# A change to a kernel

A Trainium2 kernel in Tile for eight cores. Each change is traced through the code before it is run; then its result is given, and at the end why.

## The inputs

From the reference program:

~~~python
kernel_name = 'mk_vit_tower_d1_tok_img1024_r4_9b05f6'
~~~

The reference program's inputs, by name, type and shape, before any split over the cores:

~~~text
x: bfloat16 [32, 3, 96, 96]
L0_tok_W: bfloat16 [256, 768]
L0_tok_b: bfloat16 [256]
L0_tok_cls_token: bfloat16 [1, 1, 256]
L0_tok_pos_embedding: bfloat16 [1, 37, 256]
L0_attn_Wq: bfloat16 [256, 256]
L0_attn_bq: bfloat16 [256]
L0_attn_Wk: bfloat16 [256, 256]
L0_attn_bk: bfloat16 [256]
L0_attn_Wv: bfloat16 [256, 256]
L0_attn_bv: bfloat16 [256]
L0_attn_Wo: bfloat16 [256, 256]
L0_attn_bo: bfloat16 [256]
L0_attn_gamma: bfloat16 [256]
L0_attn_beta: bfloat16 [256]
L0_ffn_switch_w: bfloat16 [256, 8]
L0_ffn_switch_b: bfloat16 [8]
L0_ffn_w1: bfloat16 [8, 256, 1024]
L0_ffn_b1: bfloat16 [8, 1024]
L0_ffn_w2: bfloat16 [8, 1024, 256]
L0_ffn_b2: bfloat16 [8, 256]
~~~

## The kernel

This version passes the check below.

~~~python
import contextlib
import numpy as np
from concourse import mybir
import concourse.bass as bass
from concourse.libnrt import PhysicalAddress, get_dma_mask_from_physical, logical_to_physical_core_id
BF = mybir.dt.bfloat16
F16 = mybir.dt.float16
F32 = mybir.dt.float32
AL = mybir.AluOpType
AF = mybir.ActivationFunctionType
AX = mybir.AxisListType
NEG = -1e30
CAP = 64
LIM = 64
def input_shard_spec():
    return {"x": (("core_a", "core_b", "hbm"), None, None, None)}
def _consts():
    import ml_dtypes
    cols = {}
    parts = []
    off = 0
    def add(name, a):
        nonlocal off
        full = np.zeros((128, a.shape[1]), np.float32)
        full[: a.shape[0]] = a
        cols[name] = (off, 128, a.shape[1])
        parts.append(full)
        off += a.shape[1]
    p = np.arange(128)
    sel = np.zeros((128, 128))
    for c in range(128):
        t = c % 64
        if t < 37:
            sel[t, c] = 1
            sel[37, c] = 1 if t > 0 else 0
            sel[38, c] = 1 if t == 0 else 0
        else:
            sel[39, c] = 1
    add("sel", sel)
    t = np.arange(37)
    mask = np.zeros((40, 37))
    mask[:37] = np.where(t[None, :] > t[:, None], NEG, 0.0)
    mask[39] = 1.0
    add("mask", mask)
    pads = [q for q in range(128) if q % 64 >= 37]
    negI = np.where((p[:, None] % 64) == t[None, :], -1.0, 0.0)
    blk = ((p[:, None] // 64) == (p[None, :] // 64)) * ((p[:, None] % 64) < 37) * 1.0
    for q, k in zip(pads, range(1, 37)):
        negI[q] = np.where(k > t, NEG, 0.0)
        blk[q] = (p % 64) == k
    add("negI", negI)
    add("blk", blk)
    add("hmask", ((p[:, None] // 16) == np.arange(8)[None, :]) * 1.0)
    add("iota8", np.where((p[:, None] % 64) < 37, np.arange(8)[None, :], -1.0))
    add("tri", (p[:, None] < p[None, :]) * 1.0)
    add("off8", np.tile(np.arange(8)[None, :] * 256.0, (128, 1)))
    add("offr", np.stack([np.arange(8) * 256.0, np.ones(8)]))
    return np.concatenate(parts, 1).astype(ml_dtypes.bfloat16), cols
def kernel(tc, ins, outs):
    nc = tc.nc
    out = outs[0]
    x = ins["x"]
    carr, cidx = _consts()
    cdram = nc.inline_tensor(carr, name="kconsts")
    NS = 8 * CAP
    with contextlib.ExitStack() as st:
        sb = st.enter_context(tc.sbuf_pool(name="sb", bufs=1))
        ps = st.enter_context(tc.psum_pool(name="ps", bufs=7))
        fps = st.enter_context(tc.psum_pool(name="fps", bufs=1))
        def pst(shape, dt=F32):
            n = int(np.prod(shape[1:]))
            t = ps.tile([128, 2048 // (4 if dt == F32 else 2)], dt, name="bank", tag="bank")
            v = t[:, 0:n]
            if len(shape) == 3:
                v = v.rearrange("p (a b) -> p a b", b=shape[2])
            elif len(shape) == 4:
                v = v.rearrange("p (a b c) -> p a b c", b=shape[2], c=shape[3])
            return v
        xa = sb.tile([72, 1536], BF, name="xa")
        nc.sync.dma_start(out=xa[:], in_=x.rearrange("b c (hp ph) w -> (b c hp) (ph w)", ph=16))
        wT = sb.tile([128, 6, 256], BF, name="wT")
        nc.scalar.dma_start_transpose(out=wT[:], in_=ins["L0_tok_W"][:, :])
        nc.scalar.preload_act_table_set("natural_log_exp_and_others")
        cst = sb.tile([128, carr.shape[1]], BF, name="cst")
        nc.sync.dma_start(out=cst[:], in_=cdram[:, :])
        def C(name):
            o, r, w = cidx[name]
            return cst[0:r, o: o + w]
        identt = sb.tile([128, 128], BF, name="identt")
        nc.gpsimd.memset(identt[:], 1.0)
        nc.gpsimd.affine_select(out=identt[:], in_=identt[:], compare_op=AL.is_equal, fill=0.0,
                                base=0, pattern=[[-1, 128]], channel_multiplier=1)
        ident = identt[:]
        pos = sb.tile([128, 256], BF, name="pos")
        nc.vector.memset(pos[:].bitcast(mybir.dt.uint32), 0)
        zt = sb.tile([128, 512], BF, name="zt")
        nc.vector.memset(zt[:].bitcast(mybir.dt.uint32), 0)
        rows = sb.tile([128, 5, 256], BF, name="rows")
        nc.vector.memset(rows[:].rearrange("p a b -> p (a b)").bitcast(mybir.dt.uint32), 0)
        swb = sb.tile([128, 8], BF, name="swb")
        nc.vector.memset(swb[:], 0.0)
        nc.sync.dma_start(out=pos[0:37, :], in_=ins["L0_tok_pos_embedding"][0])
        nc.sync.dma_start(out=pos[37:38, :], in_=ins["L0_tok_b"][:].unsqueeze(0))
        nc.sync.dma_start(out=pos[38:39, :], in_=ins["L0_tok_cls_token"][0])
        wk = sb.tile([128, 2, 256], BF, name="wk")
        wq = sb.tile([128, 2, 256], BF, name="wq")
        wv = sb.tile([128, 2, 256], BF, name="wv")
        wo = sb.tile([128, 2, 256], BF, name="wo")
        for t, n in ((wk, "Wk"), (wq, "Wq"), (wv, "Wv"), (wo, "Wo")):
            nc.sync.dma_start(out=t[:], in_=ins["L0_attn_" + n].rearrange("(a p) k -> p a k", p=128))
        bnat = sb.tile([4, 128], BF, name="bnat")
        b1n = sb.tile([64, 128], BF, name="b1n")
        nc.gpsimd.dma_start(out=bnat[0:2, :], in_=ins["L0_attn_bq"].rearrange("(a p) -> a p", p=128))
        nc.gpsimd.dma_start(out=bnat[2:4, :], in_=ins["L0_attn_bk"].rearrange("(a p) -> a p", p=128))
        swt = sb.tile([128, 2, 8], BF, name="swt")
        nc.scalar.dma_start(out=swt[:], in_=ins["L0_ffn_switch_w"].rearrange("(a p) k -> p a k", p=128))
        for i, (n, eng) in enumerate((("bv", nc.gpsimd), ("gamma", nc.sync), ("beta", nc.sync), ("bo", nc.sync))):
            eng.dma_start(out=rows[0:1, i, :], in_=ins["L0_attn_" + n][:].unsqueeze(0))
        nc.sync.dma_start(out=b1n[:], in_=ins["L0_ffn_b1"].rearrange("e (a p) -> (e a) p", p=128))
        b2 = sb.tile([128, 4, 256], BF, name="b2")
        last_small = nc.gpsimd.dma_start(out=swb[0:1, :], in_=ins["L0_ffn_switch_b"][:].unsqueeze(0))
        w1a = sb.tile([128, 8, 2, 1024], BF, name="w1a")
        w2a = sb.tile([128, 8, 8, 256], BF, name="w2a")
        w1 = []
        w2 = []
        nw = 0
        for t, n in ((w1a, "w1"), (w2a, "w2")):
            for e in range(8):
                d = nc.sync.dma_start(out=t[:, e], in_=ins["L0_ffn_" + n][e].rearrange("(a p) f -> p a f", p=128))
                nw += 1
                if nw == 8:
                    for j in range(2):
                        nc.sync.dma_start(out=b2[64 * j: 64 * j + 64], in_=ins["L0_ffn_b2"].rearrange("(k j) d -> j k d", j=2)[j].partition_broadcast(64))
                if nw == 1:
                    tc.add_manual_dep(d.ins, last_small.ins.name, mybir.DependencyInfo(
                        mybir.DependencyClass.Sync, mybir.DependencyReason.DATA), reason="bulk weights after the small loads")
        for e in range(8):
            w1.append(w1a[:, e])
            w2.append(w2a[:, e])
        epst = sb.tile([128, 1], F32, name="epst")
        nc.vector.memset(epst[:], 1e-5)
        ones = sb.tile([128, 128], BF, name="ones")
        nc.vector.memset(ones[:], 1.0)
        bosh = sb.tile([128, 8], BF, name="bosh")
        bosr = sb.tile([128, 8], BF, name="bosr")
        nc.gpsimd.memset(bosr[:], 0.0)
        xT = sb.tile([128, 6, 4, 64], BF, name="xT")
        nc.vector.memset(xT[:].rearrange("p a b c -> p (a b c)").bitcast(mybir.dt.uint32), 0)
        va = sb.tile([128, 2, 16, 17], BF, name="va")
        nc.gpsimd.memset(va[:], 1.0)
        pT = [[sb.tile([128, 296 + 32], BF, name=f"pT{g}{c}") for c in range(2)] for g in range(2)]
        for g in range(2):
            for c in range(2):
                nc.gpsimd.memset(pT[g][c][:, 296:], 1.0)
        qT = sb.tile([128, 2, 4, 64], BF, name="qT")
        nc.gpsimd.memset(qT[:], 0.0)
        iot = sb.tile([128, NS], F16, name="iot")
        ioti = sb.tile([128, NS], mybir.dt.int32, name="ioti")
        nc.gpsimd.iota(ioti[:], pattern=[[256, 8], [1, CAP]], base=1, channel_multiplier=0)
        nc.gpsimd.tensor_copy(iot[:], ioti[:])
        every = sb.tile([128, 7, 512], BF, name="every")
        hmx = sb.tile([128, 8, 74], BF, name="hmx")
        nc.gpsimd.tensor_copy(hmx[:], C("hmask").unsqueeze(2).to_broadcast((128, 8, 74)))
        nIx = sb.tile([128, 37, 8], BF, name="nIx")
        nc.gpsimd.tensor_copy(nIx[:], C("negI").unsqueeze(2).to_broadcast((128, 37, 8)))
        fbank = fps.tile([128, 512], F32, name="fbank")
        def fill(n, w=512):
            for _ in range(n):
                nc.tensor.matmul(fbank[:, 0:w], zt[:, 0:128], zt[:, 0:w], start=True, stop=True)
        def gate(n, w=256):
            for _ in range(2 * n):
                nc.tensor.matmul(fbank[:, 0:w], zt[:, 0:128], h2[:, 0, 0:w], start=True, stop=True)
        st.enter_context(tc.manual_schedule(engines={
            mybir.EngineType.PE, mybir.EngineType.DVE, mybir.EngineType.Activation}))
        fill(6)
        xav = xa[:].rearrange("p (h ph wp pw) -> p h ph wp pw", h=2, ph=8, wp=6)
        xap = sb.tile([72, 2, 6, 8, 16], BF, name="xap")
        for h in range(2):
            nc.vector.tensor_copy(xap[:, h], xav[:, h].rearrange("p ph wp pw -> p wp ph pw"))
        xps = []
        for h in range(2):
            p = pst([128, 3, 4, 36])
            pv = p.rearrange("p c b (hp wp) -> p b c hp wp", wp=6)
            for wp in range(6):
                nc.tensor.matmul(pv[:, :, :, :, wp], xap[:, h, wp].rearrange("p a b -> p (a b)"), ident[0:72, 0:72], start=True, stop=True)
            xps.append(p)
        fill(1)
        xTv = xT[:].rearrange("p (c h) b t -> p h c b t", h=2)
        nc.scalar.copy(xTv[:, 0, :, :, 1:37], xps[0])
        nc.vector.tensor_copy(xTv[:, 1, :, :, 1:37], xps[1])
        LN = {}
        def rstd(mv, name):
            ln = sb.tile([128, 1], F32, name=name + "ln")
            nc.scalar.activation(ln[:], mv[:, 1:2], AF.Ln, bias=epst[:, 0:1])
            LN[name] = ln
            rs = sb.tile([128, 1], F32, name=name + "rs")
            nc.scalar.activation(rs[:], ln[:], AF.Exp, scale=-0.5)
            return rs
        def stats(src, name):
            s6 = sb.tile([128, 6], F32, name=name + "s6")
            nc.vector.bn_stats(s6[:], src)
            mv = sb.tile([128, 2], F32, name=name + "mv")
            nc.vector.bn_aggr(mv[:], s6[:])
            return mv, rstd(mv, name)
        hb = sb.tile([128, 2, 256], F32, name="hb")
        hs = [sb.tile([128, 256], F32, name=f"hs{g}") for g in range(2)]
        xnT = sb.tile([128, 2, 256], BF, name="xnT")
        h2 = sb.tile([128, 2, 256], BF, name="h2")
        h2T = sb.tile([128, 2, 256], BF, name="h2T")
        xn2 = sb.tile([128, 2, 256], BF, name="xn2")
        onehot = sb.tile([128, 2, 8], BF, name="onehot")
        prob = sb.tile([128, 2], F32, name="prob")
        kb = sb.tile([128, 2, 8, 4, 64], BF, name="kb")
        nc.gpsimd.memset(kb[:].rearrange("p c h i t -> p (c h i) t")[:, :, 37:64], 0.0)
        kT = sb.tile([128, 2, 148], BF, name="kT")
        gb = sb.tile([128, 512], F32, name="gb")
        swbb = sb.tile([128, 8], F32, name="swbb")
        bcol = sb.tile([128, 4], F32, name="bcol")
        b1c = sb.tile([128, 64], F32, name="b1c")
        bq4 = sb.tile([128, 2], F32, name="bq4")
        wo2 = sb.tile([128, 2, 2, 256], BF, name="wo2")
        swc = sb.tile([128, 2, 2, 8], BF, name="swc")
        G = [dict(), dict()]
        def embed(g):
            G[g]["h"] = pst([128, 256])
            for k in range(6):
                nc.tensor.matmul(G[g]["h"], xT[:, k, 2 * g: 2 * g + 2, :].rearrange("p a b -> p (a b)"),
                                 wT[:, k, :], start=(k == 0), stop=False)
            nc.tensor.matmul(G[g]["h"], C("sel"), pos[:], start=False, stop=True)
        def apply1(g):
            mv, rs = G[g]["st"]
            xn = sb.tile([128, 256], BF, name=f"xn{g}")
            nc.vector.tensor_scalar(xn[:], G[g]["h"], mv[:, 0:1], rs[:, 0:1], AL.subtract, AL.mult)
            G[g]["xn"] = xn
        def xt(src, dst, eng=None):
            q = pst([128, 2, 128], BF)
            for c in range(2):
                nc.tensor.transpose(q[:, c, :], src[:, c * 128: c * 128 + 128], ident)
            if eng is None:
                nc.scalar.copy(dst, q)
            else:
                eng.tensor_copy(dst, q)
        def cmp(k, g):
            return xnT[:, k, g * 128: g * 128 + 128].rearrange("p (i t) -> p i t", t=64)[:, :, 0:37]
        def proj(g):
            for n, w in (("K", wk), ("Q", wq)):
                p = pst([128, 2, 74])
                for c in range(2):
                    for k in range(2):
                        nc.tensor.matmul(p[:, c, :], w[:, k, c * 128: c * 128 + 128], cmp(k, g), start=(k == 0), stop=(k == 1))
                G[g][n] = p
        def kev(g):
            for c in range(2):
                nc.scalar.activation(kT[:, c, g * 74: g * 74 + 74], G[g]["K"][:, c, :], AF.Identity, bias=bcol[:, 2 + c: 3 + c])
        def qev(g, c):
            nc.vector.tensor_scalar(qT[:, c, 2 * g: 2 * g + 2, 0:37], G[g]["Q"][:, c, :].rearrange("p (i t) -> p i t", t=37),
                                    0.25, bq4[:, c: c + 1], AL.mult, AL.add)
        def kbld(g, c):
            kk = kT[:, c, g * 74: g * 74 + 74].rearrange("p (i t) -> p i t", t=37)
            hm = hmx[:].rearrange("p h (i t) -> p h i t", t=37)
            n = 6 - 2 * g
            nc.vector.tensor_tensor(kb[:, c, 0:n, 2 * g: 2 * g + 2, 0:37], kk.unsqueeze(1).to_broadcast((128, n, 2, 37)), hm[:, 0:n], AL.mult)
            return nc.gpsimd.tensor_tensor(kb[:, c, n:8, 2 * g: 2 * g + 2, 0:37], kk.unsqueeze(1).to_broadcast((128, 8 - n, 2, 37)), hm[:, n:8], AL.mult)
        def vproj(g):
            p = pst([128, 256])
            for k in range(2):
                nc.tensor.matmul(p, xnT[:, k, g * 128: g * 128 + 128], wv[:, k, :], start=(k == 0), stop=False)
            nc.tensor.matmul(p, ones[:], rows[:, 0, :], start=False, stop=True)
            nc.scalar.copy(va[:, g, :, 0:16], p.rearrange("p (h d) -> p h d", d=16))
        def scores(g, c):
            S = pst([128, 8, 37])
            nc.tensor.matmul(S, C("sel"), C("mask").unsqueeze(1).to_broadcast((128, 8, 37)), start=True, stop=False)
            for j in range(2):
                nc.tensor.matmul(S[64 * j: 64 * j + 64], qT[:, c, 2 * g + j, :], kb[:, c, :, 2 * g + j, 0:37], start=False, stop=True)
            G[g]["S", c] = S
        def scoresT(g, c):
            T = pst([128, 8, 37])
            for h in range(8):
                for j in range(2):
                    nc.tensor.matmul(T[64 * j: 64 * j + 64, h, :], kb[:, c, h, 2 * g + j, :], qT[:, c, 2 * g + j, 0:37], start=(h == 0), stop=False)
            G[g]["T", c] = T
        def smax(g, c):
            m = sb.tile([128, 8], BF, name=f"m{g}{c}")
            nc.vector.tensor_reduce(m[:], G[g]["S", c], AX.X, AL.max)
            D = sb.tile([128, 37, 8], BF, name=f"D{g}{c}")
            nc.vector.tensor_tensor(D[:], m[:].unsqueeze(1).to_broadcast((128, 37, 8)), nIx[:], AL.mult)
            G[g]["D", c] = D
        def sexp(g, c):
            T = G[g]["T", c]
            nc.tensor.matmul(T, C("blk"), G[g]["D", c][:].rearrange("p t h -> p h t"), start=False, stop=True)
            nc.scalar.activation(pT[g][c][:, 0:296], T.rearrange("p a b -> p (a b)"), AF.Exp)
        def pv(g, c):
            if c == 0:
                G[g]["O"] = pst([128, 16, 17])
            O = G[g]["O"]
            for h in range(8):
                hh = c * 8 + h
                for j in range(2):
                    nc.tensor.matmul(O[64 * j: 64 * j + 64, hh, :], pT[g][c][64 * j: 64 * j + 37, h * 37: h * 37 + 64],
                                     va[64 * j: 64 * j + 37, g, hh, :], start=True, stop=True)
        def onorm(g):
            O = G[g]["O"]
            ri = sb.tile([128, 16], F32, name=f"ri{g}")
            nc.vector.reciprocal(ri[:], O[:, :, 16])
            on = sb.tile([128, 16, 16], BF, name=f"on{g}")
            nc.vector.tensor_tensor(on[:], O[:, :, 0:16], ri[:].unsqueeze(2).to_broadcast((128, 16, 16)), AL.mult)
            G[g]["on"] = on
        def oprojT(g):
            q = pst([128, 2, 128], BF)
            for c in range(2):
                nc.tensor.transpose(q[:, c, :], G[g]["on"][:].rearrange("p a b -> p (a b)")[:, c * 128: c * 128 + 128], ident)
            return q
        def oprojC(g, q):
            oT = sb.tile([128, 2, 128], BF, name=f"oT{g}")
            nc.scalar.copy(oT[:], q)
            G[g]["oT"] = oT
        def oproj(g, eng=None):
            oT = sb.tile([128, 2, 128], BF, name=f"oT{g}")
            xt(G[g]["on"][:].rearrange("p a b -> p (a b)"), oT[:], eng)
            G[g]["oT"] = oT
        def wproj(g, i):
            y = pst([128, 256])
            nc.tensor.matmul(y, ones[:], rows[:, 3 + i, :], start=True, stop=False)
            for c in range(2):
                nc.tensor.matmul(y, G[g]["oT"][:, c, :], wo2[:, c, i, :], start=False, stop=(c == 1))
            G[g]["y", i] = y
        def uproj(g):
            u = pst([128, 8])
            nc.tensor.matmul(u, ones[:], bosr[:], start=True, stop=False)
            for c in range(2):
                for i in range(2):
                    nc.tensor.matmul(u, G[g]["oT"][:, c, :], wshl[:, i, c, :], start=False, stop=(c + i == 2))
            G[g]["u"] = u
        yrs = sb.tile([128, 2], F32, name="yrs")
        yln = sb.tile([128, 2], F32, name="yln")
        ysq = sb.tile([128, 2], F32, name="ysq")
        mvt = sb.tile([128, 2, 2], F32, name="mvt")
        mvb = sb.tile([128, 2, 2], F32, name="mvb")
        vbe = sb.tile([128, 2], F32, name="vbe")
        nmb = sb.tile([128, 2], F32, name="nmb")
        hbc = sb.tile([128, 2, 256], F32, name="hbc")
        cov = sb.tile([128, 2], F32, name="cov")
        qq = sb.tile([128, 2], F32, name="qq")
        ln3 = sb.tile([128, 2], F32, name="ln3")
        rs3 = sb.tile([128, 2], F32, name="rs3")
        mean2 = sb.tile([128, 2], F32, name="mean2")
        nb3 = sb.tile([128, 2], F32, name="nb3")
        ub = sb.tile([128, 2, 8], F32, name="ub")
        uv = sb.tile([128, 2, 8], F32, name="uv")
        def one(t, g):
            return t[:, g: g + 1]
        def hbstat(g):
            s6 = sb.tile([128, 6], F32, name=f"hbs6{g}")
            nc.vector.bn_stats(s6[:], hb[:, g, :])
            G[g]["hs6"] = s6
        def hbder():
            for g in range(2):
                nc.vector.bn_aggr(mvb[:, g, :], G[g]["hs6"][:])
            nc.vector.tensor_scalar(nmb[:], mvb[:, :, 0], -2.0 / 256, None, AL.mult)
            nc.vector.tensor_scalar(vbe[:], mvb[:, :, 1], 1e-5, None, AL.add)
        def hbcen(g):
            nc.scalar.activation(hbc[:, g, :], hb[:, g, :], AF.Identity, bias=nmb[:, g: g + 1], scale=2.0 / 256)
        def ysum(g):
            yj = sb.tile([128, 256], F32, name=f"yj{g}")
            nc.scalar.activation(yj[:], G[g]["y", 0], AF.Square, accum_out=one(ysq, g))
        def ylog(g):
            nc.scalar.activation(one(yln, g), one(ysq, g), AF.Ln, bias=epst[:, 0:1], scale=1.0 / 256)
        def yexp(g):
            nc.scalar.activation(one(yrs, g), one(yln, g), AF.Exp, scale=-0.5)
        def tstat(g):
            s6 = sb.tile([128, 6], F32, name=f"ts6{g}")
            nc.vector.bn_stats(s6[:], G[g]["y", 1])
            G[g]["s6"] = s6
        def tcov(g):
            tj = sb.tile([128, 256], F32, name=f"tj{g}")
            nc.vector.scalar_tensor_tensor(tj[:], G[g]["y", 1], 1.0, hbc[:, g, :], AL.mult, AL.mult, accum_out=one(cov, g))
        def taggr(g):
            nc.vector.bn_aggr(mvt[:, g, :], G[g]["s6"][:])
        def varq(g):
            (nc.vector if g else nc.gpsimd).tensor_scalar(one(qq, g), mvt[:, g, 1:2], one(yrs, g), one(cov, g), AL.mult, AL.add)
        def log3(g):
            nc.scalar.activation(one(ln3, g), one(qq, g), AF.Ln, bias=one(vbe, g), scale=one(yrs, g))
        def exp3(g):
            nc.scalar.activation(one(rs3, g), one(ln3, g), AF.Exp, scale=-0.5)
        def meanh(g):
            nc.gpsimd.tensor_scalar(one(mean2, g), mvt[:, g, 0:1], one(yrs, g), mvb[:, g, 0:1], AL.mult, AL.add)
        def uvec(g):
            nc.vector.scalar_tensor_tensor(uv[:, g, :], G[g]["u"], one(yrs, g), ub[:, g, :], AL.mult, AL.add)
        def resid(g):
            nc.vector.scalar_tensor_tensor(h2[:, g, :], G[g]["y", 1], one(yrs, g), hb[:, g, :], AL.mult, AL.add)
        def nbias(g):
            nc.gpsimd.tensor_scalar(one(nb3, g), one(mean2, g), -1.0, one(rs3, g), AL.mult, AL.mult)
        def apply3(g):
            nc.scalar.activation(xn2[:, g, :], h2[:, g, :], AF.Identity, bias=one(nb3, g), scale=one(rs3, g))
        def routeL(g):
            L = sb.tile([128, 8], F32, name=f"L{g}")
            nc.vector.scalar_tensor_tensor(L[:], uv[:, g, :], one(rs3, g), swbb[:], AL.mult, AL.add)
            G[g]["L"] = L
        def routeM(g):
            m8 = sb.tile([128, 8], F32, name=f"m8{g}")
            nc.vector.max(m8[:], G[g]["L"][:])
            G[g]["m8"] = m8
        def routeI(g):
            mi = sb.tile([128, 8], mybir.dt.uint32, name=f"mi{g}")
            nc.vector.max_index(mi[:], G[g]["m8"][:], G[g]["L"][:])
            G[g]["mi"] = mi
        def routeO(g):
            nc.vector.tensor_tensor(onehot[:, g, :], C("iota8"), G[g]["mi"][:, 0:1].to_broadcast((128, 8)), AL.is_equal)
        def rprob(g):
            nm = sb.tile([128, 1], F32, name=f"nm{g}")
            nc.gpsimd.tensor_scalar(nm[:], G[g]["m8"][:, 0:1], -1.0, None, AL.mult)
            ex = sb.tile([128, 8], F32, name=f"ex{g}")
            G[g]["ex"] = ex
            se = sb.tile([128, 1], F32, name=f"se{g}")
            nc.scalar.activation(ex[:], G[g]["L"][:], AF.Exp, bias=nm[:, 0:1], accum_out=se[:, 0:1])
            G[g]["se"] = se
        def rprob2(g):
            nc.vector.reciprocal(prob[:, g: g + 1], G[g]["se"][:])
            if g == 0:
                nc.gpsimd.tensor_scalar(h2p[:], h2[:, 0, :], G[0]["se"][:, 0:1], None, AL.mult)
        slot = sb.tile([128, 2], F32, name="slot")
        tmp = sb.tile([128, 2, 8], F32, name="tmp")
        Sel = sb.tile([128, 2, NS], BF, name="Sel")
        xsT = sb.tile([128, 2, NS], BF, name="xsT")
        h2p = sb.tile([128, 256], BF, name="h2p")
        H = NS // 2
        def rankmm(g):
            R = pst([128, 8])
            G[g]["R"] = R
            nc.tensor.matmul(R, ones[:], C("offr"), start=True, stop=False)
            nc.tensor.matmul(R, C("tri"), onehot[:, g, :], start=False, stop=(g == 0))
            if g:
                nc.tensor.matmul(R, ones[:], onehot[:, 0, :], start=False, stop=True)
        def rank2(g):
            nc.vector.scalar_tensor_tensor(tmp[:, g, :], G[g]["R"], 1.0, onehot[:, g, :], AL.mult, AL.mult, accum_out=slot[:, g: g + 1])
        CH = ((0, 128), (128, NS))
        def mksel(g, h):
            a, b = CH[h]
            nc.vector.tensor_scalar(Sel[:, g, a: b], iot[:, a: b], slot[:, g: g + 1], None, AL.is_equal)
        XS = {}
        def xsmm(g, h):
            a, b = CH[h]
            if g == 0 and h == 0:
                XS[0] = pst([128, 2, b - a])
            for k in range(2):
                if g == 0 and h:
                    XS[k + 1] = pst([128, b - a])
                nc.tensor.matmul(XS[k + 1] if h else XS[0][:, k, :], xn2[:, g, k * 128: k * 128 + 128], Sel[:, g, a: b],
                                 start=(g == 0 and h + (k == 0) > 0), stop=(g == 1 and h + k > 0))
        def xsev(h):
            a, b = CH[h]
            if h == 0:
                nc.vector.tensor_copy(xsT[:, :, a: b], XS[0])
            else:
                nc.scalar.copy(xsT[:, 0, a: b], XS[1])
                nc.vector.tensor_copy(xsT[:, 1, a: b], XS[2])
        SelT = sb.tile([128, 4, 2, 128], BF, name="SelT")
        gp = st.enter_context(tc.sbuf_pool(name="gp", bufs=3))
        Y = []
        SelTp = {}
        def selTp(ks, g):
            if not SelTp:
                SelTp[0] = pst([128, 4, 256], BF)
            for k in ks:
                nc.tensor.transpose(SelTp[0][:, k, g * 128: g * 128 + 128], Sel[:, g, k * 128: k * 128 + 128], ident)
        def selTev():
            nc.scalar.copy(SelT[:].rearrange("p a b c -> p a (b c)"), SelTp[0])
        def yh2():
            nc.tensor.matmul(Y[0], ident, h2p[:], start=True, stop=False)
        A = {}
        ring = []
        turn = [0]
        def rbank():
            i = turn[0] % 4
            turn[0] += 1
            if len(ring) < 4:
                ring.append(pst([128, 512]))
            return ring[i]
        def layer1(e):
            p = rbank().rearrange("p (f s) -> p f s", s=CAP)
            for f in range(8):
                for k in range(2):
                    nc.tensor.matmul(p[:, f, :], w1[e][:, k, f * 128: f * 128 + 128], xsT[:, k, e * CAP: e * CAP + CAP],
                                     start=(k == 0), stop=(k == 1))
            z = gp.tile([128, 8, CAP], F32, name="z", tag="z")
            nc.vector.tensor_tensor(z[:], p, b1c[:, 8 * e: 8 * e + 8].unsqueeze(2).to_broadcast((128, 8, CAP)), AL.add)
            a = gp.tile([128, 8, CAP], BF, name="a", tag="a", bufs=8)
            nc.scalar.activation(a[:], z[:], AF.Gelu_apprx_tanh)
            A[e] = a
        def layer2(k):
            p = rbank()[:, 0:256]
            for f in range(8):
                for j in range(2):
                    nc.tensor.matmul(p[64 * j: 64 * j + 64], A[2 * k + j][:, f, :], w2[2 * k + j][:, f, :], start=(f == 0), stop=(f == 7))
            yk = gp.tile([128, 256], BF, name="yk", tag="yk", bufs=4)
            nc.vector.tensor_tensor(yk[:], p, b2[:, k, :], AL.add)
            return yk
        def layer2h(k):
            yk = gp.tile([128, 256], BF, name="yk", tag="yk", bufs=4)
            for h in range(2):
                p = rbank()[:, 0:128]
                for f in range(8):
                    for j in range(2):
                        nc.tensor.matmul(p[64 * j: 64 * j + 64], A[2 * k + j][:, f, :], w2[2 * k + j][:, f, h * 128: h * 128 + 128], start=(f == 0), stop=(f == 7))
                nc.vector.tensor_tensor(yk[:, h * 128: h * 128 + 128], p, b2[:, k, h * 128: h * 128 + 128], AL.add)
            return yk
        def combine(k, yk):
            for g in range(2):
                nc.tensor.matmul(Y[g], SelT[:, k, g, :], yk[:], start=(g == 1 and k == 0), stop=False)
        def combineh(k, yk, h):
            for g in range(2):
                nc.tensor.matmul(Y[g][:, h * 128: h * 128 + 128], SelT[:, k, g, :], yk[:, h * 128: h * 128 + 128], start=False, stop=(h == 1))
        wmean = sb.tile([128, 3], F32, name="wmean")
        swf = sb.tile([128, 2, 8], F32, name="swf")
        sg = sb.tile([128, 2, 2, 8], F32, name="sg")
        sgb = sb.tile([128, 3, 2, 8], BF, name="sgb")
        gcols = sb.tile([128, 6], F32, name="gcols")
        sgc = sb.tile([128, 2, 8], F32, name="sgc")
        pbo = sb.tile([128, 2, 8], BF, name="pbo")
        sghl = sb.tile([128, 2, 2, 8], BF, name="sghl")
        wshl = sb.tile([128, 2, 2, 8], BF, name="wshl")
        bsw = sb.tile([128, 8], F32, name="bsw")
        woT = sb.tile([128, 2, 2, 128], BF, name="woT")
        std1 = sb.tile([128, 2], F32, name="std1")
        def gcol(i):
            return gcols[:, 2 * i: 2 * i + 2].unsqueeze(2).to_broadcast((128, 2, 8))
        embed(0)
        embed(1)
        G[0]["st"] = stats(G[0]["h"], "l10")
        G[1]["st"] = stats(G[1]["h"], "l11")
        p = pst([128, 4], BF)
        nc.tensor.transpose(p, bnat[:, :], ident[0:4, 0:4])
        pg = pst([128, 512])
        nc.tensor.matmul(pg, ones[:], rows[:, 1:3, :].rearrange("p a b -> p (a b)"), start=True, stop=True)
        p2 = pst([128, 3, 8])
        nc.tensor.matmul(p2[:, 0, :], ones[:], swb[:], start=True, stop=True)
        for c in range(2):
            nc.tensor.matmul(p2[:, 1, :], ones[:], swt[:, c, :], start=(c == 0), stop=(c == 1))
        for i in range(3):
            for c in range(2):
                nc.tensor.matmul(p2[:, 2, 2 * i + c: 2 * i + c + 1], rows[:, 1 + i, c * 128: c * 128 + 128], identt[:, 0:1], start=True, stop=True)
        pw = pst([128, 2, 2, 128], BF)
        for d in range(2):
            for c in range(2):
                nc.tensor.transpose(pw[:, d, c, :], wo[:, c, d * 128: d * 128 + 128], ident)
        apply1(0)
        nc.scalar.copy(hs[0][:], G[0]["h"])
        xt(G[0]["xn"], xnT[:, :, 0:128])
        nc.vector.tensor_copy(bcol[:], p)
        apply1(1)
        nc.scalar.copy(hs[1][:], G[1]["h"])
        nc.vector.tensor_scalar(bq4[:], bcol[:, 0:2], 0.25, None, AL.mult)
        nc.vector.tensor_copy(swbb[:], p2[:, 0, :])
        nc.vector.scalar_tensor_tensor(swf[:], p2[:, 1:2, :].to_broadcast((128, 2, 8)), -1.0 / 256, swt[:], AL.mult, AL.add)
        nc.gpsimd.tensor_copy(swc[:, :, 0, :], swf[:])
        nc.gpsimd.tensor_tensor(swc[:, :, 1, :], swf[:], swc[:, :, 0, :], AL.subtract)
        nc.vector.tensor_copy(gcols[:], p2[:, 2, 0:6])
        nc.vector.tensor_copy(woT[:], pw)
        fill(1)
        proj(0)
        kev(0)
        xt(G[1]["xn"], xnT[:, :, 128:256])
        nc.scalar.copy(gb[:], pg)
        qev(0, 0)
        kbld(0, 0)
        qev(0, 1)
        kbld(0, 1)
        nc.vector.tensor_tensor(sg[:, 0], swf[:], gcol(0), AL.mult)
        nc.vector.tensor_tensor(sg[:, 1], swf[:], gcol(1), AL.mult)
        nc.vector.tensor_copy(sgb[:, 0:2], sg[:])
        nc.vector.tensor_tensor(sgb[:, 2], sg[:, 1], sgb[:, 1], AL.subtract)
        proj(1)
        kev(1)
        vproj(0)
        px = pst([128, 2, 8])
        for c in range(2):
            for i in range(2):
                nc.tensor.matmul(px[:, 0, :], xnT[:, c, 0: 128], swc[:, c, i, :], start=(c + i == 0), stop=(c + i == 2))
        for c in range(2):
            for i in range(2):
                nc.tensor.matmul(px[:, 1, :], xnT[:, c, 128: 256], swc[:, c, i, :], start=(c + i == 0), stop=(c + i == 2))
        pb = pst([128, 64], BF)
        nc.tensor.transpose(pb, b1n[:], ident[0:64, 0:64])
        nc.scalar.copy(b1c[:], pb)
        xsw = sb.tile([128, 2, 8], F32, name="xsw")
        nc.scalar.copy(xsw[:], px)
        for g in range(2):
            nc.scalar.activation(std1[:, g: g + 1], LN[f"l1{g}"][:], AF.Exp, scale=0.5)
        scores(0, 0)
        scoresT(0, 0)
        smax(0, 0)
        pm = pst([128, 3, 8])
        for c in range(2):
            for d in range(2):
                nc.tensor.matmul(pm[:, 2, c: c + 1], woT[:, d, c, :], ones[:, 0:1], start=(d == 0), stop=(d == 1))
        for i in range(3):
            for c in range(2):
                nc.tensor.matmul(pm[:, min(i, 1), :], ones[:], sgb[:, i, c, :], start=(c == 0 and i < 2), stop=(c == 1 and i != 1))
        nc.vector.scalar_tensor_tensor(sgc[:], pm[:, 0:1, :].to_broadcast((128, 2, 8)), -1.0 / 256, sg[:, 0], AL.mult, AL.add)
        nc.vector.tensor_copy(bsw[:], pm[:, 1, :])
        nc.vector.tensor_scalar(wmean[:, 0:2], pm[:, 2, 0:2], -1.0 / 256, None, AL.mult)
        nc.gpsimd.tensor_copy(sghl[:, 0], sgc[:])
        nc.gpsimd.tensor_tensor(sghl[:, 1], sgc[:], sghl[:, 0], AL.subtract)
        qev(1, 0)
        scores(0, 1)
        kbld(1, 0)
        scoresT(0, 1)
        for c in range(2):
            nc.scalar.activation(wo2[:, c, 0, :], wo[:, c, :], AF.Identity, bias=wmean[:, c: c + 1])
        smax(0, 1)
        qev(1, 1)
        last_kb = kbld(1, 1)
        nc.gpsimd.tensor_tensor(pbo[:], sgc[:], gcol(2), AL.mult)
        for c in range(2):
            nc.gpsimd.tensor_tensor(wo2[:, c, 1, :], wo2[:, c, 0, :], gb[:, 0:256], AL.mult)
        for g in range(2):
            last_hb = nc.gpsimd.tensor_tensor(hb[:, g, :], hs[g][:], gb[:, 256:512], AL.add)
            if g == 0:
                tc.add_manual_dep(last_hb.ins, last_kb.ins.name, mybir.DependencyInfo(
                    mybir.DependencyClass.NoSync, mybir.DependencyReason.DATA), reason="keys first")
        fill(1, 256)
        sexp(0, 0)
        vproj(1)
        bj = sb.tile([1, 256], F32, name="bj")
        nc.scalar.activation(bj[:], rows[0:1, 3, :], AF.Identity, scale=-1.0 / 256, accum_out=wmean[0:1, 2:3])
        nc.scalar.activation(rows[0:1, 3, :], rows[0:1, 3, :], AF.Identity, bias=wmean[0:1, 2:3])
        last_row = nc.gpsimd.tensor_tensor(rows[0:1, 4, :], rows[0:1, 3, :], gb[0:1, 0:256], AL.mult)
        ms = nc.gpsimd.memset(every[:].rearrange("p a b -> p (a b)").bitcast(mybir.dt.uint32), 0)
        for z in (last_hb, last_row):
            tc.add_manual_dep(ms.ins, z.ins.name, mybir.DependencyInfo(
                mybir.DependencyClass.NoSync, mybir.DependencyReason.DATA), reason="clear the landing area when Pool is idle")
        scores(1, 0)
        fill(1, 256)
        sexp(0, 1)
        smax(1, 0)
        scoresT(1, 0)
        pv(0, 0)
        scores(1, 1)
        sexp(1, 0)
        pv(0, 1)
        hbstat(0)
        hbstat(1)
        hbder()
        smax(1, 1)
        scoresT(1, 1)
        fill(1)
        hbcen(0)
        sexp(1, 1)
        onorm(0)
        pv(1, 0)
        hbcen(1)
        fill(1, 192)
        oproj(0)
        pv(1, 1)
        fill(1)
        wproj(0, 0)
        ysum(0)
        pc = pst([128, 5, 8])
        for c in range(2):
            for d in range(2):
                for i in range(2):
                    nc.tensor.matmul(pc[:, c, :], woT[:, d, c, :], sghl[:, i, d, :], start=(d + i == 0), stop=(d + i == 2))
        for c in range(2):
            nc.tensor.matmul(pc[:, 4, :], ones[:], pbo[:, c, :], start=(c == 0), stop=(c == 1))
        onorm(1)
        nc.vector.tensor_copy(wshl[:, 0], pc[:, 0:2, :])
        nc.vector.tensor_copy(bosr[0:1, :], pc[0:1, 4, :])
        nc.vector.tensor_copy(bosh[:], pc[:, 4, :])
        nc.vector.tensor_tensor(wshl[:, 1], pc[:, 0:2, :], wshl[:, 0], AL.subtract)
        nc.vector.tensor_tensor(bosr[32:33, :], pc[32:33, 4, :], bosh[32:33, :], AL.subtract)
        for g in range(2):
            nc.gpsimd.tensor_scalar(ub[:, g, :], xsw[:, g, :], std1[:, g: g + 1], None, AL.mult)
            nc.gpsimd.tensor_tensor(ub[:, g, :], ub[:, g, :], bsw[:], AL.add)
        q1 = oprojT(1)
        wproj(0, 1)
        oprojC(1, q1)
        ylog(0)
        yexp(0)
        uproj(0)
        tstat(0)
        tcov(0)
        taggr(0)
        varq(0)
        wproj(1, 0)
        wproj(1, 1)
        uproj(1)
        meanh(0)
        ysum(1)
        ylog(1)
        yexp(1)
        log3(0)
        exp3(0)
        uvec(0)
        tstat(1)
        tcov(1)
        taggr(1)
        uvec(1)
        varq(1)
        resid(0)
        fill(9)
        log3(1)
        meanh(1)
        exp3(1)
        routeL(0)
        nbias(0)
        resid(1)
        nbias(1)
        apply3(0)
        routeM(0)
        routeL(1)
        routeI(0)
        apply3(1)
        routeM(1)
        routeO(0)
        rankmm(0)
        routeI(1)
        routeO(1)
        rankmm(1)
        rank2(0)
        mksel(0, 0)
        fill(1, 256)
        rank2(1)
        xsmm(0, 0)
        selTp([0], 0)
        mksel(0, 1)
        mksel(1, 0)
        xsmm(1, 0)
        mksel(1, 1)
        xsmm(0, 1)
        selTp([1], 0)
        xsmm(1, 1)
        rprob(0)
        rprob(1)
        nc.scalar.preload_act_table_set("gelu_apprx_tanh_and_others")
        xsev(0)
        xsev(1)
        cnt = pst([128, 8])
        for g in range(2):
            nc.tensor.matmul(cnt, ones[:], onehot[:, g, :], start=(g == 0), stop=(g == 1))
        def overflow():
            n_most = nc.values_load(most[0:1, 0:1], min_val=0, max_val=148)
            with tc.If(n_most > LIM):
                over = sb.tile([128, 2, 8], F32, name="over")
                for g in range(2):
                    nc.vector.tensor_scalar(over[:, g, :], C("off8"), -1.0, slot[:, g: g + 1], AL.mult, AL.add)
                    nc.vector.scalar_tensor_tensor(over[:, g, :], over[:, g, :], float(LIM), onehot[:, g, :], AL.is_gt, AL.mult)
                fz = sb.tile([128, 2, 256], F32, name="fz")
                nc.vector.memset(fz[:], 0.0)
                fa = sb.tile([128, 8, 256], BF, name="fa")
                fx = sb.tile([128, 2, 256], BF, name="fx")
                fp = [pst([128, 256]) for _ in range(3)]
                for g in range(2):
                    for k in range(2):
                        nc.tensor.matmul(fp[k][:, 0:128], xn2[:, g, k * 128: k * 128 + 128], ident, start=True, stop=True)
                        nc.vector.tensor_copy(fx[:, k, g * 128: g * 128 + 128], fp[k][:, 0:128])
                with tc.For_i(0, 8, 1) as e:
                    for f in range(8):
                        p = fp[f % 2]
                        for k in range(2):
                            nc.tensor.matmul(p, w1a[:, bass.ds(e, 1), k, f * 128: f * 128 + 128].rearrange("p o f -> p (o f)"),
                                             fx[:, k, :], start=(k == 0), stop=(k == 1))
                        nc.scalar.activation(fa[:, f, :], p, AF.Gelu_apprx_tanh, bias=b1c[:, bass.ds(8 * e + f, 1)])
                    for g in range(2):
                        q = fp[2]
                        for f in range(8):
                            nc.tensor.matmul(q, fa[:, f, g * 128: g * 128 + 128],
                                             w2a[:, bass.ds(e, 1), f, :].rearrange("p o d -> p (o d)"), start=(f == 0), stop=(f == 7))
                        nc.vector.scalar_tensor_tensor(fz[:, g, :], q, over[:, g, bass.ds(e, 1)], fz[:, g, :], AL.mult, AL.add)
                fo = sb.tile([128, 2, 256], BF, name="fo")
                for g in range(2):
                    nc.vector.tensor_copy(fo[:, g, :], fz[:, g, :])
                    nc.tensor.matmul(Y[g], ident, fo[:, g, :], start=False, stop=False)
        layer1(0)
        most = sb.tile([128, 1], mybir.dt.int32, name="most")
        nc.vector.tensor_reduce(most[:], cnt, AX.X, AL.max)
        layer1(1)
        rprob2(0)
        rprob2(1)
        layer1(2)
        layer1(3)
        layer1(4)
        layer1(5)
        layer1(6)
        layer1(7)
        selTp([2, 3], 0)
        selTp([0, 1, 2, 3], 1)
        Y += [pst([128, 256]) for g in range(2)]
        yh2()
        y0 = layer2(0)
        selTev()
        y1 = layer2(1)
        y2 = layer2(2)
        y3 = layer2h(3)
        combine(0, y0)
        combine(1, y1)
        combine(2, y2)
        overflow()
        combineh(3, y3, 0)
        combineh(3, y3, 1)
        ob = sb.tile([128, 2, 256], BF, name="ob")
        nc.scalar.activation(ob[:, 0, :], Y[0], AF.Identity, scale=prob[:, 0:1])
        nc.vector.scalar_tensor_tensor(ob[:, 1, :], Y[1], prob[:, 1:2], h2[:, 1, :], AL.mult, AL.add)
        ov = out.rearrange("(r g j) t d -> t j (r g) d", g=2, j=2)
        obf = ob[:].rearrange("p g d -> p (g d)")
        for j in range(2):
            (nc.sync if j == 0 else nc.scalar).dma_start(out=ov[:, j, 0:2], in_=ob[64 * j: 64 * j + 37])
        with tc.collective(replica_groups=[list(range(8))], shared_outs=[every[:]], sems=2) as cc:
            near, far = cc.sems
            for arm in tc.SwitchCoreId([mybir.EngineType.Pool]):
                node = arm.node_id_4
                rank = arm.logical % 8
                root = arm.logical - rank
                phys = [logical_to_physical_core_id(root + r, node, trn_type="TRN2") for r in range(8)]
                masks = [get_dma_mask_from_physical(phys[r], phys[0]) for r in range(8)]
                if rank == 0:
                    cc.wait_entry_barrier(synchronizes=[every[:]])
                    cc.wait_inc(near, 2 * sum(bin(m).count("1") for m in masks[1:4]), acquire=[every[:, 0:3]])
                    cc.wait_inc(far, 2 * sum(bin(m).count("1") for m in masks[4:8]), acquire=[every[:, 3:7]])
                else:
                    to = PhysicalAddress.from_phys(phys[0], node_id=node)
                    for j in range(2):
                        cc.remote_dma(every[64 * j: 64 * j + 37, rank - 1, :], obf[64 * j: 64 * j + 37], remote_sem=near if rank < 4 else far,
                                      pid=to.pnc, routing_id=to.rid, dma_engine_mask=masks[rank])
        for a, b in ((0, 3), (3, 7)):
            for j in range(2):
                (nc.sync if j == 0 else nc.scalar).dma_start(out=ov[:, j, 2 + 2 * a: 2 + 2 * b],
                                                             in_=every[64 * j: 64 * j + 37, a: b].rearrange("p r (g d) -> p (r g) d", g=2))
~~~

## The check

Each version is built for the chip and then run in the instruction-level simulator with its race detector on. The run must end, and the outputs must be finite and agree with the reference within bounds. A version can fail by a data race, a semaphore race, a deadlock, NaN or inf, wrong values, a read of memory that it has not written, or a refusal by the build. The simulator fills memory that was never written with NaN and refuses most reads of bytes that still belong to an earlier tile. Tile gives a tile its slot at its first write; tiles of one tag take their slots in the order in which the code first writes them, while other ready work may be reordered; a deadlock over slots is found when the kernel is built. The race detector takes semaphore waits and drains, with what follows from them, as order. Queue order serves between TensorE's matmuls and transposes, except in the row-tile case below; on another engine it does not order a compute instruction's write after an earlier compute instruction's read, whatever the distance. It also counts as data races, when nothing orders them, two engines on one PSUM bank and 32-partition quadrant, reads included; two matmuls from different row tiles of one tiling mode into one bank and quadrant; and two Pool instructions in which different Q7 cores both read or both write the same 16 partitions, the cores being counted from each operand's start partition. A wait on an engine's compute instruction covers its earlier compute instructions. Most reads of SBUF or PSUM bytes last written under another tensor's name are refused, padding included.

## Change 1, to the kernel above

~~~diff
--- before.py
+++ after.py
@@ -514,7 +514,6 @@
         swf = sb.tile([128, 2, 8], F32, name="swf")
         sg = sb.tile([128, 2, 2, 8], F32, name="sg")
         sgb = sb.tile([128, 3, 2, 8], BF, name="sgb")
-        gcols = sb.tile([128, 6], F32, name="gcols")
         sgc = sb.tile([128, 2, 8], F32, name="sgc")
         pbo = sb.tile([128, 2, 8], BF, name="pbo")
         sghl = sb.tile([128, 2, 2, 8], BF, name="sghl")
@@ -523,26 +522,18 @@
         woT = sb.tile([128, 2, 2, 128], BF, name="woT")
         std1 = sb.tile([128, 2], F32, name="std1")
         def gcol(i):
-            return gcols[:, 2 * i: 2 * i + 2].unsqueeze(2).to_broadcast((128, 2, 8))
+            return xsw[:, 2, 2 * i: 2 * i + 2].unsqueeze(2).to_broadcast((128, 2, 8))
         embed(0)
         embed(1)
         G[0]["st"] = stats(G[0]["h"], "l10")
         G[1]["st"] = stats(G[1]["h"], "l11")
         p = pst([128, 4], BF)
         nc.tensor.transpose(p, bnat[:, :], ident[0:4, 0:4])
-        pg = pst([128, 512])
-        nc.tensor.matmul(pg, ones[:], rows[:, 1:3, :].rearrange("p a b -> p (a b)"), start=True, stop=True)
-        p2 = pst([128, 3, 8])
+        p2 = pst([128, 2, 8])
         nc.tensor.matmul(p2[:, 0, :], ones[:], swb[:], start=True, stop=True)
         for c in range(2):
             nc.tensor.matmul(p2[:, 1, :], ones[:], swt[:, c, :], start=(c == 0), stop=(c == 1))
-        for i in range(3):
-            for c in range(2):
-                nc.tensor.matmul(p2[:, 2, 2 * i + c: 2 * i + c + 1], rows[:, 1 + i, c * 128: c * 128 + 128], identt[:, 0:1], start=True, stop=True)
-        pw = pst([128, 2, 2, 128], BF)
-        for d in range(2):
-            for c in range(2):
-                nc.tensor.transpose(pw[:, d, c, :], wo[:, c, d * 128: d * 128 + 128], ident)
+        fill(3)
         apply1(0)
         nc.scalar.copy(hs[0][:], G[0]["h"])
         xt(G[0]["xn"], xnT[:, :, 0:128])
@@ -554,65 +545,49 @@
         nc.vector.scalar_tensor_tensor(swf[:], p2[:, 1:2, :].to_broadcast((128, 2, 8)), -1.0 / 256, swt[:], AL.mult, AL.add)
         nc.gpsimd.tensor_copy(swc[:, :, 0, :], swf[:])
         nc.gpsimd.tensor_tensor(swc[:, :, 1, :], swf[:], swc[:, :, 0, :], AL.subtract)
-        nc.vector.tensor_copy(gcols[:], p2[:, 2, 0:6])
-        nc.vector.tensor_copy(woT[:], pw)
         fill(1)
         proj(0)
         kev(0)
         xt(G[1]["xn"], xnT[:, :, 128:256])
-        nc.scalar.copy(gb[:], pg)
         qev(0, 0)
         kbld(0, 0)
         qev(0, 1)
         kbld(0, 1)
-        nc.vector.tensor_tensor(sg[:, 0], swf[:], gcol(0), AL.mult)
-        nc.vector.tensor_tensor(sg[:, 1], swf[:], gcol(1), AL.mult)
-        nc.vector.tensor_copy(sgb[:, 0:2], sg[:])
-        nc.vector.tensor_tensor(sgb[:, 2], sg[:, 1], sgb[:, 1], AL.subtract)
+        vproj(0)
         proj(1)
         kev(1)
-        vproj(0)
-        px = pst([128, 2, 8])
-        for c in range(2):
-            for i in range(2):
-                nc.tensor.matmul(px[:, 0, :], xnT[:, c, 0: 128], swc[:, c, i, :], start=(c + i == 0), stop=(c + i == 2))
-        for c in range(2):
-            for i in range(2):
-                nc.tensor.matmul(px[:, 1, :], xnT[:, c, 128: 256], swc[:, c, i, :], start=(c + i == 0), stop=(c + i == 2))
-        pb = pst([128, 64], BF)
-        nc.tensor.transpose(pb, b1n[:], ident[0:64, 0:64])
-        nc.scalar.copy(b1c[:], pb)
-        xsw = sb.tile([128, 2, 8], F32, name="xsw")
-        nc.scalar.copy(xsw[:], px)
+        pg = pst([128, 512])
+        nc.tensor.matmul(pg, ones[:], rows[:, 1:3, :].rearrange("p a b -> p (a b)"), start=True, stop=True)
+        scores(0, 0)
+        scoresT(0, 0)
+        nc.scalar.copy(gb[:], pg)
+        smax(0, 0)
+        qev(1, 0)
+        kbld(1, 0)
+        scores(0, 1)
+        scoresT(0, 1)
+        px = pst([128, 4, 16])
+        for g in range(2):
+            for c in range(2):
+                for i in range(2):
+                    nc.tensor.matmul(px[:, g, 0:8], xnT[:, c, g * 128: g * 128 + 128], swc[:, c, i, :], start=(c + i == 0), stop=(c + i == 2))
+        for i in range(3):
+            for c in range(2):
+                nc.tensor.matmul(px[:, 2, 2 * i + c: 2 * i + c + 1], rows[:, 1 + i, c * 128: c * 128 + 128], identt[:, 0:1], start=True, stop=True)
+        xsw = sb.tile([128, 3, 8], F32, name="xsw")
+        nc.scalar.copy(xsw[:, 0:2, :], px[:, 0:2, 0:8])
+        nc.scalar.copy(xsw[:, 2, 0:6], px[:, 2, 0:6])
         for g in range(2):
             nc.scalar.activation(std1[:, g: g + 1], LN[f"l1{g}"][:], AF.Exp, scale=0.5)
-        scores(0, 0)
-        scoresT(0, 0)
-        smax(0, 0)
-        pm = pst([128, 3, 8])
-        for c in range(2):
-            for d in range(2):
-                nc.tensor.matmul(pm[:, 2, c: c + 1], woT[:, d, c, :], ones[:, 0:1], start=(d == 0), stop=(d == 1))
-        for i in range(3):
-            for c in range(2):
-                nc.tensor.matmul(pm[:, min(i, 1), :], ones[:], sgb[:, i, c, :], start=(c == 0 and i < 2), stop=(c == 1 and i != 1))
-        nc.vector.scalar_tensor_tensor(sgc[:], pm[:, 0:1, :].to_broadcast((128, 2, 8)), -1.0 / 256, sg[:, 0], AL.mult, AL.add)
-        nc.vector.tensor_copy(bsw[:], pm[:, 1, :])
-        nc.vector.tensor_scalar(wmean[:, 0:2], pm[:, 2, 0:2], -1.0 / 256, None, AL.mult)
-        nc.gpsimd.tensor_copy(sghl[:, 0], sgc[:])
-        nc.gpsimd.tensor_tensor(sghl[:, 1], sgc[:], sghl[:, 0], AL.subtract)
-        qev(1, 0)
-        scores(0, 1)
-        kbld(1, 0)
-        scoresT(0, 1)
-        for c in range(2):
-            nc.scalar.activation(wo2[:, c, 0, :], wo[:, c, :], AF.Identity, bias=wmean[:, c: c + 1])
         smax(0, 1)
         qev(1, 1)
         last_kb = kbld(1, 1)
-        nc.gpsimd.tensor_tensor(pbo[:], sgc[:], gcol(2), AL.mult)
-        for c in range(2):
-            nc.gpsimd.tensor_tensor(wo2[:, c, 1, :], wo2[:, c, 0, :], gb[:, 0:256], AL.mult)
+        first = nc.gpsimd.tensor_tensor(sg[:, 0], swf[:], gcol(0), AL.mult)
+        tc.add_manual_dep(first.ins, last_kb.ins.name, mybir.DependencyInfo(
+            mybir.DependencyClass.NoSync, mybir.DependencyReason.DATA), reason="keys first")
+        nc.gpsimd.tensor_tensor(sg[:, 1], swf[:], gcol(1), AL.mult)
+        nc.gpsimd.tensor_copy(sgb[:, 0:2], sg[:])
+        nc.gpsimd.tensor_tensor(sgb[:, 2], sg[:, 1], sgb[:, 1], AL.subtract)
         for g in range(2):
             last_hb = nc.gpsimd.tensor_tensor(hb[:, g, :], hs[g][:], gb[:, 256:512], AL.add)
             if g == 0:
@@ -624,16 +599,41 @@
         bj = sb.tile([1, 256], F32, name="bj")
         nc.scalar.activation(bj[:], rows[0:1, 3, :], AF.Identity, scale=-1.0 / 256, accum_out=wmean[0:1, 2:3])
         nc.scalar.activation(rows[0:1, 3, :], rows[0:1, 3, :], AF.Identity, bias=wmean[0:1, 2:3])
+        pw = pst([128, 2, 2, 128], BF)
+        for d in range(2):
+            for c in range(2):
+                nc.tensor.transpose(pw[:, d, c, :], wo[:, c, d * 128: d * 128 + 128], ident)
+        nc.scalar.copy(woT[:], pw)
         last_row = nc.gpsimd.tensor_tensor(rows[0:1, 4, :], rows[0:1, 3, :], gb[0:1, 0:256], AL.mult)
-        ms = nc.gpsimd.memset(every[:].rearrange("p a b -> p (a b)").bitcast(mybir.dt.uint32), 0)
-        for z in (last_hb, last_row):
-            tc.add_manual_dep(ms.ins, z.ins.name, mybir.DependencyInfo(
-                mybir.DependencyClass.NoSync, mybir.DependencyReason.DATA), reason="clear the landing area when Pool is idle")
         scores(1, 0)
         fill(1, 256)
         sexp(0, 1)
         smax(1, 0)
         scoresT(1, 0)
+        pb = pst([128, 64], BF)
+        nc.tensor.transpose(pb, b1n[:], ident[0:64, 0:64])
+        nc.scalar.copy(b1c[:], pb)
+        pm = pst([128, 3, 8])
+        for c in range(2):
+            for d in range(2):
+                nc.tensor.matmul(pm[:, 2, c: c + 1], woT[:, d, c, :], ones[:, 0:1], start=(d == 0), stop=(d == 1))
+        for i in range(3):
+            for c in range(2):
+                nc.tensor.matmul(pm[:, min(i, 1), :], ones[:], sgb[:, i, c, :], start=(c == 0 and i < 2), stop=(c == 1 and i != 1))
+        nc.vector.scalar_tensor_tensor(sgc[:], pm[:, 0:1, :].to_broadcast((128, 2, 8)), -1.0 / 256, sg[:, 0], AL.mult, AL.add)
+        nc.vector.tensor_copy(bsw[:], pm[:, 1, :])
+        nc.vector.tensor_scalar(wmean[:, 0:2], pm[:, 2, 0:2], -1.0 / 256, None, AL.mult)
+        nc.gpsimd.tensor_copy(sghl[:, 0], sgc[:])
+        nc.gpsimd.tensor_tensor(sghl[:, 1], sgc[:], sghl[:, 0], AL.subtract)
+        nc.gpsimd.tensor_tensor(pbo[:], sgc[:], gcol(2), AL.mult)
+        for c in range(2):
+            nc.scalar.activation(wo2[:, c, 0, :], wo[:, c, :], AF.Identity, bias=wmean[:, c: c + 1])
+        for c in range(2):
+            last_wo = nc.gpsimd.tensor_tensor(wo2[:, c, 1, :], wo2[:, c, 0, :], gb[:, 0:256], AL.mult)
+        ms = nc.gpsimd.memset(every[:].rearrange("p a b -> p (a b)").bitcast(mybir.dt.uint32), 0)
+        for z in (last_hb, last_row, last_wo):
+            tc.add_manual_dep(ms.ins, z.ins.name, mybir.DependencyInfo(
+                mybir.DependencyClass.NoSync, mybir.DependencyReason.DATA), reason="clear the landing area when Pool is idle")
         pv(0, 0)
         scores(1, 1)
         sexp(1, 0)
~~~

### Trace

1. The diff, in order.
   - `gcols` is dropped, and `gcol` reads `xsw[:, 2, ...]` instead.
   - `pg` and `pw` leave the early block, `p2` shrinks to [128, 2, 8], and `fill(3)` comes in.
   - The early `gcols`, `woT`, `gb` and DVE `sg`/`sgb` lines go. `vproj(0)` moves before `proj(1)`.
   - `pg`, `scores(0, 0)` and `scoresT(0, 0)` are resequenced. `px` becomes [128, 4, 16] and takes the column sums, and `xsw` becomes [128, 3, 8].
   - `sg`/`sgb` move to Pool behind `last_kb`.
   - `pw` and `woT` (now on ScalarE) follow the `rows` update.
   - `pb`, `pm`, `sgc`, `sghl`, `pbo` and `wo2` follow `scoresT(1, 0)`. The `every` memset also waits on `last_wo`.

2. Names. Does anything still use `gcols`, `p2[:, 2]` or an `xsw` not yet bound? The removed `tensor_copy(gcols[:], p2[:, 2, 0:6])` was the only writer and `gcol` the only reader. `gcol` looks up `xsw` when called. Its first call is in `first = ...gcol(0)`, after `xsw = sb.tile([128, 3, 8]...)`; the last is `gcol(2)` in `pbo`. Indices run 0:2, 2:4 and 4:6, and `nc.scalar.copy(xsw[:, 2, 0:6], px[:, 2, 0:6])` writes exactly 0:6. Columns 6:8 stay unwritten, and `ub` reads only `xsw[:, 0]` and `xsw[:, 1]`. No unwritten byte is read.

3. `px` accumulation. The view holds 64 fp32, within one 2 KiB bank. For g=0 the four matmuls (c,i) = 00, 01, 10, 11 start at c+i=0 and stop at 2. Then g=1 starts in columns 16:24. The Trainium skill's PSUM page says a first matmul clears the written-bits of the whole bank but keeps data; group 0 is complete by then, so its sum stays. The six column sums are single matmuls at columns 32..37, each start and stop, with nothing accumulating across them. Both ScalarE copies follow, and no other engine reads the bank.

4. Does the i=2 column sum still see the original `bo`? It reads `rows[:, 3, ...]`, which ScalarE later rewrites in place: `nc.scalar.activation(rows[0:1, 3, :], ..., bias=wmean[0:1, 2:3])`. The `px` loop is traced before `vproj(1)` and `bj`, so the rewrite is a write after read and Tile makes ScalarE wait for TensorE. The value is the uncentred `bo`, as before. `last_row` reads row 3 after the rewrite, and `gb` was copied much earlier.

5. PSUM slots: seven banks for tag "bank", handed out in TensorE program order since that engine is under manual schedule.
   - First trip: xps0, xps1, h0, h1, p, p2 and the xn0 transpose fill seven. K0 and Q0 need two back, and both `xps` copies are already earlier on ScalarE and DVE. The xn1 transpose, vproj(0), K1 and Q1 take h0, h1, p, p2 or xn0, whose readers (`apply1`, `hs` copies, `bcol`, `swbb`, `swf`) all precede.
   - Middle: pg, S00, T00, S01, T01, px with Q1 live make seven at most, if K1 and earlier banks are free. K1 is freed by `kev(1)`, earlier on ScalarE. pg is freed by `gb`, S00 by `smax(0, 0)`, neither needing a later TensorE line.
   - Later: vproj(1), pw, S10, T10, pb, pm and O0. T00 is freed by `sexp(0, 0)` before vproj(1) is written, T01 by `sexp(0, 1)` before T10. S01 and Q1 go through `smax(0, 1)` and `qev(1, 1)`.
   - S11 and T11: T10 is freed by `sexp(1, 0)` before T11. vproj(1), pw, S10, pb and pm all have readers placed earlier. Held at T11: O0, S11, T11. The remaining sequence matches the old one.
   No tile waits for a release that stands behind it.

6. Could the new Pool chain close a cycle? TensorE `pm` waits for `sgb` (Pool) and `woT` (ScalarE). Pool `first` waits for `last_kb`, `swf` and `xsw`. `last_kb` needs `kev(1)` and `hmx`; `xsw` needs `px`, which needs `swc`, made by Pool from `swf` well before. `woT` needs only `pw`. DVE reaches `sgc` after `smax(1, 0)`, which needs `scores(1, 0)`, earlier on TensorE. ScalarE's `wo2[:, c, 0, :]` waits for DVE's `wmean[:, 0:2]`, itself behind `pm`, and stands before the exponent of `sexp(1, 0)`. TensorE before `pm` needs only `sexp(0, 1)`'s matmul and `D01`. `last_hb` gets a manual edge to `last_kb`, and the memset to three earlier instructions. Every edge points back in program order, so there is no cycle.

7. Legality on Pool. `sg`, `swf`, `xsw` and `sgb` are SBUF, so the ban on PSUM for GpSimd is respected. Shapes are [128, 2, 8] with a step-0 broadcast on the last dim; output starts at partition 0. Do two Pool instructions touch the same 16 partitions from different cores? All the new operands start at partition 0, so core k keeps partitions 16k..16k+15. The reads `sg` to `sgb` and `sgb[:, 1]` to `sgb[:, 2]` are tile dependencies that Tile tracks.

8. Bank sharing between engines. `pm` has three DVE readers; Pool takes `sgc` only from SBUF. `pw` and `pb` are read by ScalarE alone, `pg` likewise. `pb` is a 64-row transpose, hence another row extent than its neighbours. Its bank is its own while live, and the next owner waits for `b1c`. `pT` products in `pv` write quadrants 64j, and the old owner's release reaches TensorE through a semaphore.

9. `wmean`: ScalarE accumulates into `wmean[0:1, 2:3]` before DVE writes `wmean[:, 0:2]`. Bytes are disjoint, and the bias columns c=0,1 come only from DVE. `pm[:, 1]` starts at i=1, c=0 and closes at i=2, c=1; `pm[:, 0]` is closed by then. The arithmetic is the same as before.

10. Late readers: `wproj`, `pc`, `ub` and `layer1` read `wo2`, `sghl`/`pbo`, `bsw` and `b1c`, all written earlier in the text. `every` is cleared before the collective, which takes it as `shared_outs`. Space falls slightly.

11. Weighing: every suspicion closes on a printed line. The riskiest new access is the `rows[:, 3]` column sum moved close to its in-place rewrite. The `px` loop standing before `bj`, plus Tile's write-after-read wait, closes it. Next is the crowding of seven banks, closed by readers that precede each reuse. The forecast is a pass.

Verdict before the run: it passes the check (chance of passing: 88 in 100).

### Result

The version passed the check.

## Why change 1 passed

A near version read memory that it had not written, or went out of bounds:

~~~text
concourse.bass_interp.WorkerFailure: Worker process crashed during simulation: 1 (exit code 1), 2 (exit code 1), 3 (exit code 1), 4 (exit code 1), 5 (exit code 1), 6 (exit code 1), 7 (exit code 1), 8 (exit code 1)
Worker 1 raised RuntimeError: Attempt to read data for psum tensor bank_428 (id: 20) accessed memory that's potentially conflicting with
- bank_364 (line 72, id: 13)
(The other workers' errors are in this exception's `raised`, and on stderr.)
~~~

From that version to this one:

~~~diff
--- before.py
+++ after.py
@@ -576,5 +576,6 @@
                 nc.tensor.matmul(px[:, 2, 2 * i + c: 2 * i + c + 1], rows[:, 1 + i, c * 128: c * 128 + 128], identt[:, 0:1], start=True, stop=True)
         xsw = sb.tile([128, 3, 8], F32, name="xsw")
-        nc.scalar.copy(xsw[:], px[:, 0:3, 0:8])
+        nc.scalar.copy(xsw[:, 0:2, :], px[:, 0:2, 0:8])
+        nc.scalar.copy(xsw[:, 2, 0:6], px[:, 2, 0:6])
         for g in range(2):
             nc.scalar.activation(std1[:, g: g + 1], LN[f"l1{g}"][:], AF.Exp, scale=0.5)
~~~

The change packs the column sums into `px[:, 2, 0:6]`, while the `swc` products fill `px[:, 0:2, 0:8]`. Columns 6 and 7 of `px[:, 2]` are written by no matmul. The break would come from an evacuation that takes a whole 8-wide row.

The near version did that: `nc.scalar.copy(xsw[:], px[:, 0:3, 0:8])` read those two columns. The bank had an earlier owner of the same tag, and the simulator refused the read: `bank_428` "accessed memory that's potentially conflicting with" `bank_364`. The message does not name the instruction; since only this copy differs and its split form passes, `bank_428` is `px`.

Here the copy is split. `nc.scalar.copy(xsw[:, 0:2, :], px[:, 0:2, 0:8])` takes two rows fully written by the `swc` products, and `nc.scalar.copy(xsw[:, 2, 0:6], px[:, 2, 0:6])` takes exactly the six sums, since `2 * i + c` runs 0 to 5. `xsw[:, 2, 6:8]` then stays unwritten, but `gcol` reads only 0:2, 2:4 and 4:6, and `ub` reads rows 0 and 1.

The deciding rule, from the check and the message: most reads of bytes that still belong to an earlier tile are refused, this ScalarE copy's among them.

On a chip. No chip run of this version is shown, and a pass in the simulator leaves that open.

The trace in hindsight. The forecast was right, and step 2 came nearest: it quoted the copy of `px[:, 2, 0:6]`, but matched only the writes and reads of `xsw`. It did not state that `px[:, 2, 6:8]` is unwritten in PSUM, and step 11 ranked the `rows` read riskiest.

Step 5, "h0, h1, p, p2 or xn0, whose readers (`apply1`, `hs` copies, `bcol`, `swbb`, `swf`) all precede", holds, though the list leaves out the `bn_stats` reads of h0 and h1 and the ScalarE copy in `xt` that reads xn0; those precede too. Step 5's "Held at T11: O0, S11, T11" is three banks of seven, and holds as an upper count in text order, since `smax(1, 1)`, the reader of S11, stands before `scoresT(1, 1)`.

Step 6, "`xsw` needs `px`, which needs `swc`", holds. Step 9, "ScalarE accumulates into `wmean[0:1, 2:3]` before DVE writes", follows the text order; the bytes are disjoint.

Step 6's "needs only `sexp(0, 1)`'s matmul and `D01`" is too narrow: `scores(1, 0)` and `scoresT(1, 0)` also need `kb` and `qT`, whose writers stand earlier. Step 7's "Shapes are [128, 2, 8]" fits the `gcol` products, but the copy into `sgb[:, 0:2]` is [128, 2, 2, 8]. Step 10's "Space falls slightly" is false: dropping `gcols` saves 32 bytes per partition, its 24 being padded to 32, while `xsw` grows by 32, so the space stays the same.

The pass settles the doubts on slots and cycles in steps 5 and 6 for this build.

To carry over. When small results are packed into a reused PSUM bank, compare each evacuation's columns with the columns the matmuls write, since one rectangular copy over rows of unequal width can read bytes of the bank's earlier tile.
